# A change to a kernel

A Trainium2 kernel in raw Bass for eight cores. Each change is traced through the code before it is run; then its result is given, and at the end why.

## The reference

~~~python
import numpy as np
import jax
import jax.numpy as jnp
def _softmax(x, axis=-1):
    return jax.nn.softmax(x, axis=axis)
def _gelu(x):
    return jax.nn.gelu(x, approximate=True)
def _silu(x):
    return jax.nn.silu(x)
def _sigmoid(x):
    return jax.nn.sigmoid(x)
def _layernorm(x, axis=-1, eps=1e-5):
    m = jnp.mean(x, axis=axis, keepdims=True)
    v = jnp.var(x, axis=axis, keepdims=True)
    return (x - m) / jnp.sqrt(v + eps)
def _scatter_add(tgt, idx, src, axis=0):
    return tgt.at[idx].add(src)
def _segment_sum(src, seg, n):
    return jax.ops.segment_sum(src, seg, n)
kernel_name = 'mk_conv_preact_d2_conv_nhwc384_e50372'
def setup_inputs(seed: int = 0):
    np.random.seed(seed)
    _w = jnp.asarray
    def _rec_inputs():
        import jax
        import jax.numpy as jnp
        _gk = jax.random.key(seed)
        x = -0.000357 + 1 * jax.random.normal(jax.random.fold_in(_gk, 1), (16, 56, 56, 384), jnp.float32)
        return x
    x = _rec_inputs()
    def _L0_conv_setup():
        import jax, jax.numpy as jnp
        import numpy as np
        SHIFT_SIZE = 5
        PAD = SHIFT_SIZE // 2
        def _shift_list(pad, C):
            base = list(range(-pad, pad + 1)) + list(range(pad - 1, -pad, -1))
            n = C // len(base) + 1
            return (base * n)[:C]
        def cycle_shift_vertical(x, pad):
            B, C, H, W = x.shape
            shifts = jnp.array(_shift_list(pad, C))
            padded = jnp.pad(x, ((0, 0), (0, 0), (pad, pad), (0, 0)))
            row_idx = pad + jnp.arange(H)[None, :] - shifts[:, None]
            return jnp.take_along_axis(padded, row_idx[None, :, :, None], axis=2)
        key = jax.random.key(seed)
        ks = jax.random.split(key, 11)
        B, H, W, C = (16, 56, 56, 384)
        Cq = C // 4
        s = lambda k, shp, fan: jax.random.normal(k, shp, jnp.float32) * (1.0 / np.sqrt(fan))
        return {'x': jax.random.normal(ks[0], (B, H, W, C), jnp.float32), 'w_h': s(ks[1], (C, C), C), 'b_h': jnp.zeros((C,), jnp.float32), 'w_c': s(ks[2], (C, C), C), 'b_c': jnp.zeros((C,), jnp.float32), 'w_r1': s(ks[3], (C, Cq), C), 'b_r1': jnp.zeros((Cq,), jnp.float32), 'w_r2': s(ks[4], (Cq, 3 * C), Cq), 'b_r2': jnp.zeros((3 * C,), jnp.float32), 'w_p': s(ks[5], (C, C), C), 'b_p': jnp.zeros((C,), jnp.float32)}
    _L0_conv_all = _L0_conv_setup()
    _L0_conv_in = {k: v for k, v in _L0_conv_all.items() if k in ('w_h', 'b_h', 'w_c', 'b_c', 'w_r1', 'b_r1', 'w_r2', 'b_r2', 'w_p', 'b_p', )}
    del _L0_conv_all
    def _L1_conv_setup():
        import jax, jax.numpy as jnp
        import numpy as np
        WINDOW = (1, 5, 20)
        FILL = 1.0
        def box_sum(x, axis, w):
            if w == 1:
                return x
            lo = w // 2
            hi = w - lo - 1
            xm = jnp.moveaxis(x, axis, -1)
            shp = xm.shape
            xr = xm.reshape(-1, 1, shp[-1])
            k = jnp.ones((1, 1, w), x.dtype)
            y = jax.lax.conv_general_dilated(xr, k, window_strides=(1,), padding=[(lo, hi)])
            return jnp.moveaxis(y.reshape(shp), -1, axis)
        key = jax.random.key(seed)
        x = jax.random.normal(key, (2, 256, 256, 384), dtype=jnp.float32)
        return {'x': x}
    _L1_conv_all = _L1_conv_setup()
    _L1_conv_in = {k: v for k, v in _L1_conv_all.items() if k in ()}
    del _L1_conv_all
    return {
        "x": x,
        "L0_conv_w_h": _L0_conv_in["w_h"],
        "L0_conv_b_h": _L0_conv_in["b_h"],
        "L0_conv_w_c": _L0_conv_in["w_c"],
        "L0_conv_b_c": _L0_conv_in["b_c"],
        "L0_conv_w_r1": _L0_conv_in["w_r1"],
        "L0_conv_b_r1": _L0_conv_in["b_r1"],
        "L0_conv_w_r2": _L0_conv_in["w_r2"],
        "L0_conv_b_r2": _L0_conv_in["b_r2"],
        "L0_conv_w_p": _L0_conv_in["w_p"],
        "L0_conv_b_p": _L0_conv_in["b_p"],
    }
def reference(x, L0_conv_w_h, L0_conv_b_h, L0_conv_w_c, L0_conv_b_c, L0_conv_w_r1, L0_conv_b_r1, L0_conv_w_r2, L0_conv_b_r2, L0_conv_w_p, L0_conv_b_p):
    import jax
    import jax.numpy as jnp
    def _L0_conv_ref(x, w_h, b_h, w_c, b_c, w_r1, b_r1, w_r2, b_r2, w_p, b_p):
        import jax, jax.numpy as jnp
        import numpy as np
        SHIFT_SIZE = 5
        PAD = SHIFT_SIZE // 2
        def _shift_list(pad, C):
            base = list(range(-pad, pad + 1)) + list(range(pad - 1, -pad, -1))
            n = C // len(base) + 1
            return (base * n)[:C]
        def cycle_shift_vertical(x, pad):
            B, C, H, W = x.shape
            shifts = jnp.array(_shift_list(pad, C))
            padded = jnp.pad(x, ((0, 0), (0, 0), (pad, pad), (0, 0)))
            row_idx = pad + jnp.arange(H)[None, :] - shifts[:, None]
            return jnp.take_along_axis(padded, row_idx[None, :, :, None], axis=2)
        B, H, W, C = x.shape
        xs = cycle_shift_vertical(jnp.transpose(x, (0, 3, 1, 2)), PAD)
        xs = jnp.transpose(xs, (0, 2, 3, 1))
        x_h = xs @ w_h + b_h
        x_w = x_h
        x_c = x @ w_c + b_c
        a = jnp.mean(x_h + x_w + x_c, axis=(1, 2))
        a = jax.nn.gelu(a @ w_r1 + b_r1, approximate=False) @ w_r2 + b_r2
        a = a.reshape(B, C, 3).transpose(2, 0, 1)
        a = jax.nn.softmax(a, axis=0)[:, :, None, None, :]
        out = x_h * a[0] + x_w * a[1] + x_c * a[2]
        return out @ w_p + b_p
    def _L1_conv_ref(x):
        import jax, jax.numpy as jnp
        import numpy as np
        WINDOW = (1, 5, 20)
        FILL = 1.0
        def box_sum(x, axis, w):
            if w == 1:
                return x
            lo = w // 2
            hi = w - lo - 1
            xm = jnp.moveaxis(x, axis, -1)
            shp = xm.shape
            xr = xm.reshape(-1, 1, shp[-1])
            k = jnp.ones((1, 1, w), x.dtype)
            y = jax.lax.conv_general_dilated(xr, k, window_strides=(1,), padding=[(lo, hi)])
            return jnp.moveaxis(y.reshape(shp), -1, axis)
        w0, w1, w2 = WINDOW
        s = box_sum(box_sum(x, 1, w0), 2, w1)
        num = box_sum(s * s, 3, w2)
        d = box_sum(box_sum(box_sum(x * x, 1, w0), 2, w1), 3, w2)
        c0 = box_sum(jnp.ones((x.shape[1],), x.dtype), 0, w0)
        c1 = box_sum(jnp.ones((x.shape[2],), x.dtype), 0, w1)
        norm = c0[:, None] * c1[None, :]
        denum = d * norm[None, :, :, None]
        return jnp.nan_to_num(num / denum, nan=FILL)
    def _gn(v, G=32, eps=1e-5):
        B_, H_, W_, C_ = v.shape
        g = v.reshape(B_, H_, W_, G, C_ // G)
        m = jnp.mean(g, axis=(1, 2, 4), keepdims=True)
        s = jnp.var(g, axis=(1, 2, 4), keepdims=True)
        return ((g - m) / jnp.sqrt(s + eps)).reshape(v.shape)
    def _ln_c(v, eps=1e-6):
        m = jnp.mean(v, axis=-1, keepdims=True)
        s = jnp.var(v, axis=-1, keepdims=True)
        return (v - m) / jnp.sqrt(s + eps)
    def _ln_t(v, eps=1e-5):
        m = jnp.mean(v, axis=-1, keepdims=True)
        s = jnp.var(v, axis=-1, keepdims=True)
        return (v - m) / jnp.sqrt(s + eps)
    def _to_tokens(v):
        B_, H_, W_, C_ = v.shape
        return v.reshape(B_, H_ * W_, C_)
    def _from_tokens(t, like):
        return t.reshape(like.shape)
    x = x + _L0_conv_ref(_gn(x), L0_conv_w_h, L0_conv_b_h, L0_conv_w_c, L0_conv_b_c, L0_conv_w_r1, L0_conv_b_r1, L0_conv_w_r2, L0_conv_b_r2, L0_conv_w_p, L0_conv_b_p)
    x = x + _L1_conv_ref(_gn(x))
    return x
_drawn_inputs = setup_inputs
def setup_inputs(seed=0):
    import zlib
    import numpy as np
    out = dict(_drawn_inputs(seed))
    spreads = {'L0_conv_b_h': (0.0, 0.1),
     'L0_conv_b_c': (0.0, 0.1),
     'L0_conv_b_r1': (0.0, 0.523),
     'L0_conv_b_r2': (0.0, 0.1),
     'L0_conv_b_p': (0.0, 0.1)}
    factors = {}
    for name, (base, spread) in spreads.items():
        noise = np.random.default_rng([zlib.crc32(name.encode()), seed]).standard_normal(out[name].shape)
        drawn = base * np.exp(spread * noise) if base else spread * noise
        out[name] = jnp.asarray(drawn.astype(out[name].dtype))
    for name, factor in factors.items():
        out[name] = (out[name] * factor).astype(out[name].dtype)
    return out
~~~

## The kernel

This version passes the check below. Parts that the changes do not touch are left out, as marked.

~~~python
import numpy as np
import concourse.bass as bass
from concourse import mybir
from contextlib import ExitStack
WINDOW_W, WINDOW_C = 5, 20
LOW, HIGH = WINDOW_C // 2, WINDOW_C - WINDOW_C // 2 - 1
SHIFT_PERIOD = 8
SHIFTS = (-2, -1, 0, 1, 2, 1, 0, -1)
MOVED = tuple(r for r in range(SHIFT_PERIOD) if SHIFTS[r])
STILL = tuple(r for r in range(SHIFT_PERIOD) if not SHIFTS[r])
GROUPS = 32
EPS = 1e-5
TINY = 2.0 ** -63
P = 128
CORES = 8
ERF_TOP = (-2.72614225801306e-10, 2.77068142495902e-08, -2.10102402082508e-06, -5.69250639462346e-05,
           -7.34990630326855e-04, -2.95459980854025e-03, -1.60960333262415e-02)
ERF_LOW = (0.0, 0.0, -1.45660718464996e-05, -2.13374055278905e-04, -1.68282697438203e-03,
           -7.37332916720468e-03, -1.42647390514189e-02)
def geometry(shape):
    B, H, W, C = shape
    g = dict(B=B, H=H, W=W, C=C, KT=C // P, NPX=H * W, ROWS=8)
    g["PITCH"] = W + 2
    g["CHUNKS"] = H // g["ROWS"]
    g["CPX"] = g["ROWS"] * W
    return g
def edge_rows(C):
    KT, rows, at = C // P, [], 0
    for k in range(KT - 1):
        rows.append((k, P - LOW, LOW, at))
        at += LOW
    for k in range(1, KT):
        rows.append((k, 0, HIGH, at))
        at += HIGH
    return rows, at
def channel_slabs(C):
    KT, each = C // P, P // SHIFT_PERIOD
    def block(t, r):
        return [t * P + q * SHIFT_PERIOD + r for q in range(each)]
    last = [block(KT - 1, r) for r in MOVED]
    more = SHIFT_PERIOD - len(MOVED)
    slabs = [sum([block(t, r) for r in MOVED] + last[more * t:more * (t + 1)], []) for t in range(KT - 1)]
    rest = sum(last[more * (KT - 1):], [])
    return slabs, rest, [c for c in range(C) if c % SHIFT_PERIOD in STILL]
def constant_blob(g):
    C, KT, W, H = g["C"], g["KT"], g["W"], g["H"]
    blobs, at = ([], []), {}
    def put(name, a, blob=0):
        full = np.zeros((P, a.shape[1]), np.float32)
        full[:a.shape[0]] = a
        n = sum(b.shape[1] for b in blobs[blob])
        blobs[blob].append(full)
        at[name] = (n, n + a.shape[1])
# ... lines 54 to 60 left out
    slabs, rest, _ = channel_slabs(C)
# ... lines 62 to 67 left out
    rows, _ = edge_rows(C)
    for m in range(KT):
        edge = np.zeros((P, P))
# ... lines 71 to 92 left out
    def __init__(self, eng, sem, per_image, image):
        self.eng, self.sem, self.per, self.base, self.k = eng, sem, per_image, per_image * image, 0
    def __call__(self, ins):
        self.k += 1
        ins.then_inc(self.sem, 1)
    def settle(self):
        self.eng.wait_ge(self.sem, self.base + self.k)
    def then(self, ins):
        self(ins)
        self.settle()
    def end(self):
        assert self.k == self.per, (self.k, self.per)
def build(nc, g, at, xP, whT, whsT, wcT, w_p, w_r1, w_r2, vecs, blob, ones, outP):
    f32, f16, bf16 = mybir.dt.float32, mybir.dt.float16, mybir.dt.bfloat16
    ALU, ACT, AX = mybir.AluOpType, mybir.ActivationFunctionType, mybir.AxisListType
    B, H, W, C, KT, NPX = (g[k] for k in ("B", "H", "W", "C", "KT", "NPX"))
    ROWS, CHUNKS, CPX, PITCH = (g[k] for k in ("ROWS", "CHUNKS", "CPX", "PITCH"))
    assert B == 2
    CQ = w_r1.shape[1]
    BANK = 512
    HALO = 2 * W
    SLAB = ROWS * PITCH
    LEAD = WINDOW_W
    ROW = LEAD + SLAB
    WS = 64.0
    GM = KT * CHUNKS
    NF = 2 * KT
    SLOT = (0, 1, 2, 0, 1, 2, 1)
    SLOTS = 3
    USES = [SLOT.count(s) for s in range(SLOTS)]
    slabs, rest, still = channel_slabs(C)
    FULL, REST = len(slabs), len(rest)
    REST_K = 3 * REST
    NH = FULL * P + REST_K
    EACH = P // SHIFT_PERIOD
    STILL_AT, STILL_STEP = STILL[0], STILL[1] - STILL[0]
    XG0, XG1, XH, XA = 14, 15, 12, 10
    READS = ((0, 1, 2, 3, 4, 5, 6), (6, 5, 4, 0, 1, 2, 3))
    STAGED = (4, 5, 6)
    EDGES, EDGE_N = edge_rows(C)
    LOWROW = P // 2
    EDGE_K = LOWROW + EDGE_N
    x_v = xP.rearrange("b n p (t q) -> b n p t q", t=KT)
    out_v = outP.rearrange("b n p (t q) -> b n p t q", t=KT)
    ctx = ExitStack()
    with ctx:
        def sb(name, shape, dt=f32):
            return ctx.enter_context(nc.sbuf_tensor(name, shape, dt))
        def sem(name):
            return ctx.enter_context(nc.semaphore(name))
        cst = sb("cst", [P, blob.shape[1]])
        one16 = sb("one16", [P, 2 * ones.shape[1]], bf16)
        parts = dict(wh=KT * (NH + len(still)), wcc=2 * KT * C, wp16=KT * C, wr2=KT * P * 3, r_h=KT * CQ, r_c=KT * CQ)
        arena = sb("arena", [P, sum(parts.values())])
        def part_of_arena(name):
            a = 0
            for other, n in parts.items():
                if other == name:
                    return arena[:, a:a + n]
                a += n
# ... lines 153 to 171 left out
        x1 = sb("x1", [P, CHUNKS, KT, ROW])
        x1_flat = x1[:, :, :, :].rearrange("p c t n -> p (c t n)")
# ... lines 174 to 177 left out
        edge = sb("edge", [P, 2, 2, SLAB])
        def ratio_rows(flat):
            return flat.rearrange("p (t n) -> p t n", t=KT)
        ratios = [ratio_rows(a) for a in (
            w16[:, 0, :, :, :].rearrange("p f k c -> p (f k c)").bitcast(f32)[:, 0:KT * ROW],
            xin[:, :, :, :].rearrange("p s t q -> p (s t q)")[:, 0:KT * ROW],
            stg_flat[:, KT * SLAB:KT * (SLAB + ROW)])]
# ... lines 185 to 226 left out
        lost = sb("lost", [P, KT])
        bias2 = sb("bias2", [P, KT])
        tinyc = sb("tinyc", [P, 1])
        ps_m = [ctx.enter_context(nc.psum_tensor(f"ps_m{s}", [P, BANK], f32)) for s in range(2)]
        ps_num = [ctx.enter_context(nc.psum_tensor(f"ps_num{s}", [P, BANK], f32)) for s in range(KT)]
        ps_den = [ctx.enter_context(nc.psum_tensor(f"ps_den{s}", [P, BANK], f32)) for s in range(2)]
        ps_p = ctx.enter_context(nc.psum_tensor("ps_p", [P, BANK], f32))
        fold_ps = [*ps_num, *ps_den]
        spare_edge = sh[:, :, :, :].rearrange("p s k n -> p (s k n)")
        E_N = 2 * SLAB
        second = ratio_rows(spare_edge[:, 4 * E_N:4 * E_N + 2 * KT * ROW].bitcast(f32))
        def squares(done):
            return second if done >= CHUNKS and (done - CHUNKS) % 2 == 0 else xq
        def squares_last(done):
            return max((d + 1 for d in range(done) if squares(d) is squares(done)), default=0)
# ... lines 242 to 246 left out
        def buffer(done):
            return buffers[done % 2 if done < CHUNKS else (2, 3, 1, 0)[(done - CHUNKS) % 4]]
        def window_sums(done):
            return buffer(done)[0][:, 0, :, :] if done < CHUNKS else image1_sums[done - CHUNKS]
        def last_use(done):
            return max((d for d in range(done) if buffer(d)[0] is buffer(done)[0]), default=None)
        def lent(t, start, n, parts=P):
            return x1_flat[0:parts, t * NPX + start:t * NPX + start + n]
        def by_tile(a):
            return a.rearrange("p (t n) -> p t n", t=KT)
        wh_in, wp_in = (by_tile(lent(n, 0, KT * C)) for n in range(2))
        wr1 = by_tile(lent(0, 2 * KT * C, KT * CQ))
        def k(name, parts=P):
            a, b = at[name]
            return cst[0:parts, a:b]
        def k16(name):
            a, b = at[name]
            return one16[:, a:b]
# ... lines 265 to 271 left out
        def rows_of(a, lead):
            return a[:, lead:lead + SLAB].rearrange("p (r w) -> p r w", w=PITCH)[:, :, 0:W]
        def high(a):
            return a.bitcast(bf16).rearrange("p (n h) -> p n h", h=2)[:, :, 1]
        def windows(a):
            return a.rearrange("p (r w) -> p r w", w=PITCH)[:, :, WINDOW_W // 2:WINDOW_W // 2 + W]
        def shifted(eng, slot, times):
            eng.wait_ge(s_sh[slot], 16 * len(MOVES) * times)
            eng.wait_ge(s_shr[slot], 16 * len(REST_MOVES) * times)
        def folded(c):
            return (REST_K if c == FULL else P), (KT + c if c < KT else c - KT)
        def staged(img, d):
            return img > 0 and d in STAGED
        def x_chunk(img, d, part):
            if staged(img, d):
                return stg[:, STAGED.index(d), :, part, :]
            return hl[:, :, part, HALO + d * CPX:HALO + (d + 1) * CPX]
        def x_loaded(img, c):
            return xin[:, c % 2, :, :] if img else first_x[c]
        def x1_rows(kt, c):
            return rows_of(x1[:, c, kt, :], LEAD)
        def ratio_tile(done, n):
            return rows_of(ratio(done)[:, n, :], LEAD)
        def pixels(bank):
            return bank.rearrange("p (r w) -> p r w", w=W)
        def ratio(done):
            return ratios[done % len(ratios)]
        s_const = sem("small_const_loaded")
# ... lines 300 to 307 left out
        s_one = sem("zeros_and_ones_loaded")
# ... lines 309 to 359 left out
        s_me = sem("x1_written")
# ... lines 361 to 368 left out
        s_tap = sem("cut_windows_scaled")
        s_sq = sem("sums_squared")
        s_e = [sem(f"edges_copied{b}") for b in range(2)]
        s_el = sem("edges_low_written")
        s_den = sem("den_ready")
        s_num = sem("num_ready")
        s_ln = sem("log_written")
        s_rec = sem("reciprocal_written")
        s_rat = sem("ratio_written")
        s_st = [sem(f"x1_stored{c}") for c in range(CHUNKS)]
        s_acc = [sem(f"ratio_added{b}") for b in range(len(ratios))]
        s_last = sem("last_ratio_added")
        def wait(eng, s, value):
            if value > 0:
                eng.wait_ge(s, value)
        ROUND_READ = ("read:0 read:1 read:2 read:3 read:4 read:5 read:6 moments0 lost norm0 hidden gate bias",)
        ROUND_FOLD = ("fold:0 late:5 fold:1 late:6 fold:2 fold:3 fold:4 fold:5",)
        ROUND_FIRST = (
# ... lines 387 to 394 left out
        ROUND_BOTH = (
            "staged moments1 fold:0 fold:1 norm1 square:0 fold:2 fold:3 fix:0 fold:4 fold:5 clear ssq:0 energy:0 edges:0 "
            "square:1 project:0.0 keep:0.0 project:0.1 keep:0.1 fix:1 edge:0 energy:1 ssq:1 edges:1 project:0.2 keep:0.2 "
            "window:0@2",
        ) + tuple(
            f"tile:{c}.0 tile:{c}.1 tile:{c}.2 window:{c + 2} square:{c + 2} project:{c + 1}.0 keep:{c + 1}.0 "
            f"edge:{c + 1} fix:{c + 2} energy:{c + 2} project:{c + 1}.1 keep:{c + 1}.1 ssq:{c + 2} edges:{c + 2} "
            f"project:{c + 1}.2 keep:{c + 1}.2 window:{c + 1}@2"
            for c in range(CHUNKS - 1))
        LEFT = CHUNKS - 1
        ROUND_LAST = (
            f"moments1 tile:{LEFT}.0@1 norm1 square:0 fix:0 tile:{LEFT}.1@1 ssq:0 energy:0 edges:0 square:1 "
            f"tile:{LEFT}.2@1 fix:1 energy:1 ssq:1 edges:1 square:2 edge:0 fix:2",
        ) + tuple(f"energy:{c + 2} tile:{c}.0 ssq:{c + 2} edges:{c + 2} tile:{c}.1 tile:{c}.2 square:{c + 3} "
                  f"edge:{c + 1} fix:{c + 3}" for c in range(CHUNKS))
        BY_CHUNK = ("square", "window", "fix", "ssq", "energy", "edges", "edge", "tile")
        def items(words, i):
            for word in " ".join(words).split():
                word, _, img = word.partition("@")
                what, _, at_ = word.partition(":")
                c, _, n = at_.partition(".")
                c, n = int(c or 0), int(n or 0)
                if what not in BY_CHUNK or c < CHUNKS:
                    yield (what, c, n), int(img or i)
        def rounds(do):
            for words, i in ((ROUND_READ, -1), (ROUND_FOLD, 0), (ROUND_FIRST, 0), (ROUND_BOTH, 1), (ROUND_LAST, 2)):
                for it, img in items(words, i):
                    do(it, img)
        EARLY = 2
        BY_POOL = (0, 1, 2, 4)
        LATE = (5, 6)
        LAST_SLAB = [name for name in at if name.startswith("slab")][-1]
        block = ctx.enter_context(nc.Block())
        def shift(eng, i, c, moves, ready):
            same = [d for d in range(CHUNKS) if SLOT[d] == SLOT[c]]
            prev = [d for d in same if d < c]
            if prev:
                eng.wait_ge(s_mm, GM * i + KT * (prev[-1] + 1))
            elif i:
                eng.wait_ge(s_mm, GM * (i - 1) + KT * (same[-1] + 1))
            for place, row, parts, tiles, src_parts in moves:
                a = HALO + c * CPX - SHIFTS[place] * W
                eng.dma_start(sh[row:row + EACH, SLOT[c], parts, 2:2 + CPX],
                              hl[place:P:SHIFT_PERIOD, tiles, src_parts, a:a + CPX]).then_inc(ready[SLOT[c]], 16)
        MOVES, REST_MOVES = [], []
        for j, place in enumerate(MOVED):
# ... lines 441 to 468 left out
        def _(sp):
            def load_x(c):
                sp.dma_start(first_x[c], x_v[0, READS[0][c]]).then_inc(s_x0[c], 16)
            def load_w(dst, src, ready):
                sp.dma_start(dst, src.rearrange("(t p) n -> p t n", p=P)).then_inc(ready, 16)
            def load_ones(first, last, ready):
                a, b = at[first][0], at[last][1]
                sp.dma_start(one16[:, a:b].bitcast(f32), ones[:, a // 2:b // 2]).then_inc(ready, 16)
            for c in range(4):
                load_x(c)
            load_w(wh_in, whT, s_w)
            load_w(wr1, w_r1, s_w)
            load_x(4)
            small = at["small"][1]
            sp.dma_start(cst[:, 0:small], blob[:, 0:small]).then_inc(s_const, 16)
            sp.dma_start(vec[:, :], vecs).then_inc(s_vec, 16)
            for c in range(5, CHUNKS):
                load_x(c)
            load_ones("group00", LAST_SLAB, s_one)
            load_w(wc[:, :, :], wcT, s_wc)
            sp.dma_start(wr2, w_r2.rearrange("p (s n) -> p s n", s=3)).then_inc(s_w2, 16)
            load_w(wp_in, w_p, s_wp)
            load_w(wh[:, :, :], whsT, s_ws)
            sp.dma_start(cst[:, small:], blob[:, small:]).then_inc(s_big, 16)
            load_ones("edge0", f"edge{KT - 1}", s_edge)
            def do(it, i):
                what, c, n = it
                if what == "read" and i >= 0 and c + 2 < CHUNKS:
                    img = i + 1
                    sp.wait_ge(s_pf, CHUNKS * img + c + 1)
                    sp.dma_start(xin[:, c % 2, :, :], x_v[img, READS[img][c + 2]]).then_inc(s_x[c % 2], 16)
                elif what == "fold" and i == 0 and c == NF - 1:
                    sp.wait_ge(s_f, NF)
                    for r in range(2):
                        sp.dma_start(xin[:, r, :, :], x_v[1, READS[1][r]]).then_inc(s_x[r], 16)
                elif what == "staged":
                    sp.wait_ge(s_mm, GM * i)
                    for m, d in enumerate(STAGED):
                        a = HALO + d * CPX
                        sp.dma_start(hl[:, :, :, a:a + CPX], stg[:, m, :, :, :]).then_inc(s_stc, 16)
                elif what == "edges":
                    done = CHUNKS * (i - 1) + c
                    if i == B:
                        sp.wait_ge(s_zero, 3 + 1 + 2)
                    wait(sp, s_el, done - 1)
                    sp.wait_ge(s_sq, done + 1)
                    sp.wait_ge(s_tap, done + 1)
                    for kt, first, count, row in EDGES:
                        sp.dma_start(buffer(done)[1][row:row + count, :, :],
                                     buffer(done)[0][first:first + count, :, kt, :]).then_inc(s_e[done % 2], 16)
                elif what == "keep" and n == KT - 1:
                    sp.wait_ge(s_me, GM * i + KT * (c + 1))
                    sp.dma_start(out_v[i, c], x1[:, c, :, :]).then_inc(s_st[c], 16)
                shifts(sp, what, c, n, i, MOVES, s_sh)
            rounds(do)
            for c in range(CHUNKS):
                sp.wait_ge(s_st[c], 16 * B)
            for b in range(len(ratios)):
                sp.wait_ge(s_acc[b], 16 * len(range(b, CHUNKS * B - 1, len(ratios))))
            sp.wait_ge(s_last, 16 * KT)
        @block.gpsimd
        def _(pool):
            def clear_pads(a, done):
                nc.gpsimd.memset(a[:, :, 0:LEAD], 0.0).then_inc(done, 1)
                nc.gpsimd.memset(a[:, :, LEAD:ROW].rearrange("p m (r w) -> p m r w", w=PITCH)[:, :, :, W:PITCH],
                                 0.0).then_inc(done, 1)
            nc.gpsimd.memset(tinyc[:, :], TINY).then_inc(s_zero, 1)
            nc.gpsimd.memset(xq[:, :, :], 0.0).then_inc(s_zero, 1)
            nc.gpsimd.memset(edge[:, :, :, :], 0.0).then_inc(s_zero, 1)
            def do(it, i):
                what, c, n = it
                if what == "moments1" and i == B:
                    pool.wait_ge(s_mm, GM * B)
                    for free in [second, *(ed for _, ed in buffers[2:])]:
                        nc.gpsimd.memset(free, 0.0).then_inc(s_zero, 1)
                elif what == "clear":
                    pool.wait_ge(s_mm, GM)
                    pool.wait_ge(s_f, NF * B)
                    pool.wait_ge(s_stc, 16 * len(STAGED))
                    for r in ratios:
                        clear_pads(r, s_rz)
                elif what == "tile" and CHUNKS * (i - 1) + c == CHUNKS * B - 1:
                    done = CHUNKS * (i - 1) + c
                    pool.wait_ge(s_rat, KT * done + n + 1)
                    pool.wait_ge(s_st[c], 16 * i)
                    pool.dma_start(out_v[i - 1, c][:, n, :], ratio(done)[:, n, :], accum_op=ALU.add).then_inc(s_last, 16)
                elif what == "tile" and n == KT - 1:
                    done = CHUNKS * (i - 1) + c
                    pool.wait_ge(s_rat, KT * (done + 1))
                    pool.wait_ge(s_st[c], 16 * i)
                    pool.dma_start(out_v[i - 1, c], ratio(done), accum_op=ALU.add).then_inc(s_acc[done % len(ratios)], 16)
                elif what == "read" and i < 0:
                    if c in BY_POOL:
                        pool.wait_ge(s_hi, c + 1)
                        nc.gpsimd.tensor_tensor(x_chunk(0, READS[0][c], 1), first_x[c], x_chunk(0, READS[0][c], 0),
                                                ALU.subtract).then_inc(s_pl, 1)
                elif what == "gate" and i < 0:
                    pool.wait_ge(s_sR, 3)
                    pool.wait_ge(s_wlo, 1)
                    clear_pads(x1[:, :, :, :].rearrange("p c t n -> p (c t) n"), s_x1z)
                shifts(pool, what, c, n, i, REST_MOVES, s_shr)
            rounds(do)
        def rstd_start(act, s_v, s_l, s_r, var, lnv, rs, i):
            act.wait_ge(s_v, i + 1)
            nc.scalar.activation(lnv[:, :], var[:, :], ACT.Ln).then_inc(s_l, 1)
            act.wait_ge(s_l, i + 1)
            nc.scalar.activation(rs[:, :], lnv[:, :], ACT.Exp, scale=-0.5).then_inc(s_r, 1)
        @block.scalar
        def _(act):
            nc.scalar.preload_act_table_set("natural_log_exp_and_others")
            def branch(s, dst, f):
                act.wait_ge(s_sR, 1 + 2 * s)
                nc.scalar.activation(dst[:, :, :], by_tile(ps_num[s][:, 0:KT * CQ]), ACT.Copy,
                                     scale=f).then_inc(s_rw, 1)
            def do(it, i):
                what, c, n = it
                if what == "norm0":
# ... lines 586 to 588 left out
                    if img:
                        act.wait_ge(s_mm, GM * i + KT)
                        for s in range(SLOTS):
                            shifted(act, s, USES[s] * img)
# ... lines 593 to 671 left out
                elif what == "ssq":
                    done = CHUNKS * (i - 1) + c
                    act.wait_ge(s_fix, done + 1)
                    if i == B:
                        act.wait_ge(s_mm, GM * B)
                        if last_use(done) is not None:
                            act.wait_ge(s_num, KT * (last_use(done) + 1))
                    for kt in range(KT):
                        ins = nc.scalar.activation(buffer(done)[0][:, 0, kt, :], window_sums(done)[:, kt, :], ACT.Square,
                                                   bias=nb5[:, kt:kt + 1], scale=rs1[:, kt:kt + 1])
                    ins.then_inc(s_sq, 1)
                elif what == "tile":
                    done = CHUNKS * (i - 1) + c
                    m = KT * done + n
                    act.wait_ge(s_den, m + 1)
                    if n == 0:
                        if done == 0:
                            act.wait_ge(s_rz, len(ratios) * 2)
                        wait(act, s_acc[done % len(ratios)], 16 * (done // len(ratios)))
                    r = ratio_tile(done, n)
                    nc.scalar.activation(r, pixels(ps_den[m % 2][:, 0:CPX]), ACT.Ln, bias=tinyc[:, :],
                                         scale=float(WINDOW_W)).then_inc(s_ln, 1)
                    act.wait_ge(s_ln, m + 1)
                    nc.scalar.activation(r, r, ACT.Exp, scale=-1.0).then_inc(s_rec, 1)
            act.wait_ge(s_zero, 3)
            rounds(do)
        def newton(step, var, rs, tmp):
            step.then(nc.vector.tensor_tensor(tmp[:, :], rs[:, :], rs[:, :], ALU.mult))
            step.then(nc.vector.scalar_tensor_tensor(tmp[:, :], var[:, :], -0.5, tmp[:, :], ALU.mult, ALU.mult))
            step.then(nc.vector.scalar_tensor_tensor(rs[:, :], tmp[:, :], 1.5, rs[:, :], ALU.add, ALU.mult))
        @block.vector
        def _(dve):
            chains = {}
            def bias_sum():
                dve.wait_ge(s_vec, 16)
                nc.vector.tensor_scalar(bias2[:, :], cols[:, 0, :], 2.0, None, ALU.mult).then_inc(s_sRc, 1)
                dve.wait_ge(s_sRc, 1)
                nc.vector.tensor_tensor(bias2[:, :], bias2[:, :], cols[:, 1, :], ALU.add).then_inc(s_sRc, 1)
            def setup():
                dve.wait_ge(s_sR, 2)
                nc.vector.tensor_tensor(hconst[:, :], hc_ps, br1[:, :], ALU.add).then_inc(s_sRc, 1)
                dve.wait_ge(s_sRc, 3)
            def in_parts(step, mp):
                halves = high(mp[:, :, :, :].rearrange("p t k s -> p (t k s)")).rearrange(
                    "p (t k s) -> p t k s", k=3, s=2)
                step.then(nc.vector.tensor_tensor(mp[:, :, 1, :], mp[:, :, 0, :], halves[:, :, 0, :], ALU.subtract))
                return nc.vector.tensor_tensor(mp[:, :, 2, :], mp[:, :, 1, :], halves[:, :, 1, :], ALU.subtract)
            def joined(step, gs, ps, share):
                step.then(nc.vector.tensor_reduce(gs[:, :, :], ps.rearrange("p m (k s) -> p m s k", s=2), AX.X,
                                                  ALU.add))
                step.then(nc.vector.tensor_scalar(gs[:, :, :], gs[:, :, :], share, None, ALU.mult))
            def moments(step, st, mp, tmp):
                for kt in range(KT):
                    ins = nc.vector.bn_aggr(mp[:, kt, 0, :], st[:, kt, :, :].rearrange("p c s -> p (c s)"))
                step.then(ins)
                step.then(nc.vector.tensor_tensor(tmp[:, 0:KT], mp[:, :, 0, 0], mp[:, :, 0, 0], ALU.mult))
                step.then(nc.vector.tensor_tensor(mp[:, :, 0, 1], mp[:, :, 0, 1], tmp[:, 0:KT], ALU.add))
            def do(it, i):
# ... lines 730 to 938 left out
                elif what == "energy":
                    done = CHUNKS * (i - 1) + c
                    dve.wait_ge(s_q, done + 1)
                    if i == B:
                        dve.wait_ge(s_mm, GM * B)
                        if last_use(done) is not None:
                            dve.wait_ge(s_num, KT * (last_use(done) + 1))
                    for kt in range(KT):
                        nc.vector.tensor_tensor_scan(buffer(done)[0][:, 1, kt, :], squares(done)[:, kt, LEAD:ROW],
# ... lines 948 to 951 left out
                    for side in range(2):
                        a = WINDOW_W // 2 + side * (W - 2)
                        ins = nc.vector.tensor_tensor(
                            cut[:, :, :, a:a + 2], cut[:, :, :, a:a + 2],
                            k("taps")[:, 2 * side:2 * side + 2].unsqueeze(1).unsqueeze(1).to_broadcast(
                                [P, KT, ROWS, 2]), ALU.mult)
                    ins.then_inc(s_tap, 1)
                elif what == "edge":
                    done = CHUNKS * (i - 1) + c
                    dve.wait_ge(s_e[done % 2], 16 * len(EDGES) * (done // 2 + 1))
                    up, down = (buffer(done)[1][a:a + LOWROW, :, :].rearrange("p q n -> p (q n)") for a in (0, LOWROW))
                    nc.vector.tensor_tensor(high(down), up, high(up), ALU.subtract).then_inc(s_el, 1)
                elif what == "tile":
                    m = KT * (CHUNKS * (i - 1) + c) + n
                    dve.wait_ge(s_num, m + 1)
                    dve.wait_ge(s_rec, m + 1)
                    r = ratio_tile(CHUNKS * (i - 1) + c, n)
                    nc.vector.scalar_tensor_tensor(r, pixels(ps_num[n][:, 0:CPX]), TINY, r, ALU.add,
                                                   ALU.mult).then_inc(s_rat, 1)
            rounds(do)
        @block.tensor
        def _(pe):
            def group_moments(dst, mp, kinds):
                for q, (kind, m) in enumerate((kind, m) for kind in kinds for m in range(KT)):
                    near = [t for t in range(KT) if f"{kind}{t}{m}" in at]
                    for t in near:
                        last = nc.tensor.matmul(dst[:, q, :], k16(f"{kind}{t}{m}"),
                                                high(mp[:, t, :, :].rearrange("p k s -> p (k s)")),
                                                start=(t == near[0]), stop=(t == near[-1]))
                return last
            def branch(s, src):
                for n in range(KT):
                    for t in range(KT):
                        last = nc.tensor.matmul(ps_num[s][:, n * CQ:(n + 1) * CQ], src[:, t, n * P:(n + 1) * P],
                                                wr1[:, t, :], start=(t == 0), stop=(t == KT - 1))
                last.then_inc(s_sR, 1)
            def bank(done, n, q):
                return (ps_den[(KT * done + n) % 2] if q else ps_num[n])[:, 0:CPX]
            def own_channels(done, n, q):
                m = KT * done + n
                if q:
                    wait(pe, s_ln, m - 1)
                else:
                    wait(pe, s_rat, m - KT + 1)
                nc.tensor.matmul(bank(done, n, q), k("band32"), windows(buffer(done)[0][:, q, n, :]), start=True,
                                 stop=False)
            def near_channels(done, n, q):
                edges = buffer(done)[1]
                nc.tensor.matmul(bank(done, n, q), k16(f"edge{n}")[0:EDGE_K, :], windows(high(edges[0:EDGE_K, q, :])),
                                 start=False, stop=True).then_inc(s_den if q else s_num, 1)
            pe.wait_ge(s_w, 16 * 2)
            branch(0, wh_in)
            pe.wait_ge(s_sRc, 2)
            for t in range(KT):
                last = nc.tensor.matmul(hc_ps, wr1[:, t, :], bias2[:, t:t + 1], start=(t == 0), stop=(t == KT - 1))
            last.then_inc(s_sR, 1)
            def do(it, i):
                what, c, n = it
                if what == "norm0":
                    pe.wait_ge(s_one, 16)
                    pe.wait_ge(s_m0, i + 2)
                    group_moments(stat_ps, mp0, ("group", "slab")).then_inc(s_g0, 1)
                    if i < 0:
# ... lines 1015 to 1024 left out
                            last = nc.tensor.matmul(h_ps, r[:, t, :], hx[:, s, t:t + 1],
                                                    start=(s == 0 and t == 0), stop=(s == 1 and t == KT - 1))
                    last.then_inc(s_h, 1)
                elif what == "gate":
                    pe.wait_ge(s_gel, i + 2)
                    pe.wait_ge(s_w2, 16)
                    for m in range(KT):
                        for s in range(3):
                            last = nc.tensor.matmul(a_ps[:, m, s:s + 1], wr2[:, s, m * P:(m + 1) * P], gel[:, :],
                                                    start=True, stop=True)
                    last.then_inc(s_a, 1)
                elif what == "bias":
                    pe.wait_ge(s_wlo, 1)
                    pe.wait_ge(s_ca, XA * (i + 2))
                    for m in range(KT):
# ... lines 1040 to 1056 left out
                elif what == "project":
                    m = KT * c + n
                    wait(pe, s_me, GM * i + m - 1)
                    if n == 0:
                        nth = sum(1 for e in range(c) if SLOT[e] == SLOT[c])
# ... lines 1062 to 1082 left out
                elif what == "tile":
                    done = CHUNKS * (i - 1) + c
                    if n == 0:
                        pe.wait_ge(s_sq, done + 1)
                        pe.wait_ge(s_tap, done + 1)
                        if done == 0:
                            pe.wait_ge(s_fl, NF * B)
                            pe.wait_ge(s_big, 16)
                            pe.wait_ge(s_edge, 16)
                        for m in range(EARLY if done == CHUNKS else 0):
                            for q in (1, 0):
                                own_channels(done, m, q)
                        pe.wait_ge(s_el, done + 1)
                    for q in (1, 0):
                        if done != CHUNKS or n >= EARLY:
                            own_channels(done, n, q)
                        near_channels(done, n, q)
            rounds(do)
def kernel(x, L0_conv_w_h, L0_conv_b_h, L0_conv_w_c, L0_conv_b_c, L0_conv_w_r1, L0_conv_b_r1, L0_conv_w_r2,
           L0_conv_b_r2, L0_conv_w_p, L0_conv_b_p):
    import concourse.bacc as bacc
    from concourse.bass_utils import run_bass_kernel_spmd
    x = np.asarray(x)
    B, H, W, C = x.shape
    per = B // CORES
    g = geometry((per, H, W, C))
    (blob, ones), at = constant_blob(g)
    n, KT, q = g["CHUNKS"], g["KT"], g["CPX"]
    xP = x.reshape(B, n, q, KT, P).transpose(0, 1, 4, 3, 2).reshape(B, n, P, KT * q)
    slabs, rest, still = channel_slabs(C)
    in_slabs = np.array(sum(slabs, []) + 3 * rest + still)
    b_r1 = np.asarray(L0_conv_b_r1)
    vecs = [np.asarray(b).reshape(KT, P).T for b in (L0_conv_b_h, L0_conv_b_c, L0_conv_b_p)]
    vecs += [np.asarray(L0_conv_b_r2).reshape(KT, P, 3).transpose(1, 0, 2).reshape(P, KT * 3)]
    vecs += [np.pad(b_r1, (0, P - len(b_r1)))[:, None]]
    vecs = np.concatenate(vecs, 1)
    shared = dict(whT=np.asarray(L0_conv_w_h).T, whsT=np.asarray(L0_conv_w_h)[in_slabs].T,
                  wcT=np.asarray(L0_conv_w_c).T, w_p=L0_conv_w_p, w_r1=L0_conv_w_r1,
                  w_r2=np.asarray(L0_conv_w_r2).reshape(-1, C, 3).transpose(0, 2, 1).reshape(-1, 3 * C),
                  vecs=vecs, blob=blob, ones=ones)
    shared = {name: np.ascontiguousarray(a) for name, a in shared.items()}
    cores = [dict(xP=np.ascontiguousarray(xP[c * per:(c + 1) * per]), **shared) for c in range(CORES)]
    nc = bacc.Bacc("TRN2", target_bir_lowering=False, num_devices=CORES)
    args = {name: nc.dram_tensor(f"in_{name}", a.shape, mybir.dt.from_np(a.dtype), kind="ExternalInput").ap()
            for name, a in cores[0].items()}
    row = WINDOW_W + g["ROWS"] * g["PITCH"]
    args["outP"] = nc.dram_tensor("out_xP", (per, n, P, KT * row), mybir.dt.float32, kind="ExternalOutput").ap()
    build(nc, g, at, **args)
    arrays = [{f"in_{name}": a for name, a in one.items()} for one in cores]
    done = run_bass_kernel_spmd(nc, arrays, core_ids=list(range(CORES))).results
    outP = np.concatenate([done[c]["out_xP"] for c in range(CORES)], axis=0).reshape(B, n, P, KT, row)
    outP = outP[..., WINDOW_W:].reshape(B, n, P, KT, g["ROWS"], g["PITCH"])[..., :W]
    return np.ascontiguousarray(outP.transpose(0, 1, 4, 5, 3, 2)).reshape(B, H, W, C)
~~~

## The check

Each version is built for the chip and then run in the instruction-level simulator with its race detector on. The run must end, and the outputs must be finite and agree with the reference within bounds. A version can fail by a data race, a semaphore race, a deadlock, NaN or inf, wrong values, a read of memory that it has not written, or a refusal by the build. The simulator fills memory that was never written with NaN and refuses most reads of bytes that still belong to an earlier tile. The race detector takes semaphore waits and drains, with what follows from them, as order. Queue order serves between TensorE's matmuls and transposes, except in the row-tile case below; on another engine it does not order a compute instruction's write after an earlier compute instruction's read, whatever the distance. It also counts as data races, when nothing orders them, two engines on one PSUM bank and 32-partition quadrant, reads included; two matmuls from different row tiles of one tiling mode into one bank and quadrant; and two Pool instructions in which different Q7 cores both read or both write the same 16 partitions, the cores being counted from each operand's start partition. A wait on an engine's compute instruction covers its earlier compute instructions. Most reads of SBUF or PSUM bytes last written under another tensor's name are refused, padding included.

## Change 1, to the kernel above

~~~diff
--- before.py
+++ after.py
@@ -227,9 +227,12 @@
         lost = sb("lost", [P, KT])
         bias2 = sb("bias2", [P, KT])
         tinyc = sb("tinyc", [P, 1])
-        ps_m = [ctx.enter_context(nc.psum_tensor(f"ps_m{s}", [P, BANK], f32)) for s in range(2)]
-        ps_num = [ctx.enter_context(nc.psum_tensor(f"ps_num{s}", [P, BANK], f32)) for s in range(KT)]
-        ps_den = [ctx.enter_context(nc.psum_tensor(f"ps_den{s}", [P, BANK], f32)) for s in range(2)]
+        ps_md = ctx.enter_context(nc.psum_tensor("ps_md", [P, 4, BANK], f32))
+        ps_nums = ctx.enter_context(nc.psum_tensor("ps_nums", [P, KT, BANK], f32))
+        ps_m = [ps_md[:, s, :] for s in range(2)]
+        ps_den = [ps_md[:, 2 + s, :] for s in range(2)]
+        ps_num = [ps_nums[:, s, :] for s in range(KT)]
+        ps_dens = ps_md[:, 1:1 + KT, :]
         ps_p = ctx.enter_context(nc.psum_tensor("ps_p", [P, BANK], f32))
         fold_ps = [*ps_num, *ps_den]
         spare_edge = sh[:, :, :, :].rearrange("p s k n -> p (s k n)")
@@ -292,6 +295,10 @@
             return rows_of(x1[:, c, kt, :], LEAD)
         def ratio_tile(done, n):
             return rows_of(ratio(done)[:, n, :], LEAD)
+        def ratio_all(done):
+            return ratio(done)[:, :, LEAD:ROW].rearrange("p t (r w) -> p t r w", w=PITCH)[:, :, :, 0:W]
+        def all_pixels(banks):
+            return banks[:, :, 0:CPX].rearrange("p t (r w) -> p t r w", w=W)
         def pixels(bank):
             return bank.rearrange("p (r w) -> p r w", w=W)
         def ratio(done):
@@ -395,19 +402,20 @@
         ROUND_BOTH = (
             "staged moments1 fold:0 fold:1 norm1 square:0 fold:2 fold:3 fix:0 fold:4 fold:5 clear ssq:0 energy:0 edges:0 "
             "square:1 project:0.0 keep:0.0 project:0.1 keep:0.1 fix:1 edge:0 energy:1 ssq:1 edges:1 project:0.2 keep:0.2 "
-            "window:0@2",
+            "window:0@2 project:1.0 keep:1.0 project:1.1 keep:1.1 project:1.2 keep:1.2 window:1@2 edge:1",
         ) + tuple(
-            f"tile:{c}.0 tile:{c}.1 tile:{c}.2 window:{c + 2} square:{c + 2} project:{c + 1}.0 keep:{c + 1}.0 "
-            f"edge:{c + 1} fix:{c + 2} energy:{c + 2} project:{c + 1}.1 keep:{c + 1}.1 ssq:{c + 2} edges:{c + 2} "
-            f"project:{c + 1}.2 keep:{c + 1}.2 window:{c + 1}@2"
-            for c in range(CHUNKS - 1))
-        LEFT = CHUNKS - 1
+            f"tile:{c}.0 tile:{c}.1 tile:{c}.2 window:{c + 2} square:{c + 2} project:{c + 2}.0 keep:{c + 2}.0 "
+            f"fix:{c + 2} energy:{c + 2} project:{c + 2}.1 keep:{c + 2}.1 ssq:{c + 2} edges:{c + 2} "
+            f"project:{c + 2}.2 keep:{c + 2}.2 window:{c + 2}@2 edge:{c + 2}"
+            for c in range(CHUNKS - 2))
+        LEFT = CHUNKS - 2
         ROUND_LAST = (
-            f"moments1 tile:{LEFT}.0@1 norm1 square:0 fix:0 tile:{LEFT}.1@1 ssq:0 energy:0 edges:0 square:1 "
-            f"tile:{LEFT}.2@1 fix:1 energy:1 ssq:1 edges:1 square:2 edge:0 fix:2",
-        ) + tuple(f"energy:{c + 2} tile:{c}.0 ssq:{c + 2} edges:{c + 2} tile:{c}.1 tile:{c}.2 square:{c + 3} "
-                  f"edge:{c + 1} fix:{c + 3}" for c in range(CHUNKS))
-        BY_CHUNK = ("square", "window", "fix", "ssq", "energy", "edges", "edge", "tile")
+            f"moments1 tile:{LEFT}.0@1 tile:{LEFT}.1@1 norm1 square:0 tile:{LEFT}.2@1 tile:{LEFT + 1}.0@1 fix:0 fix:1 "
+            f"energy:0 ssq:0 edges:0 square:1 tile:{LEFT + 1}.1@1 tile:{LEFT + 1}.2@1 energy:1 ssq:1 edges:1 square:2 "
+            f"edge:0 fix:2",
+        ) + tuple(f"energy:{c + 2} dens:{c} nums:{c} logs:{c} edge:{c + 1} ssq:{c + 2} edges:{c + 2} ratio:{c} "
+                  f"fix:{c + 3} square:{c + 3}" for c in range(CHUNKS))
+        BY_CHUNK = ("square", "window", "fix", "ssq", "energy", "edges", "edge", "tile", "dens", "nums", "logs", "ratio")
         def items(words, i):
             for word in " ".join(words).split():
                 word, _, img = word.partition("@")
@@ -420,7 +428,6 @@
             for words, i in ((ROUND_READ, -1), (ROUND_FOLD, 0), (ROUND_FIRST, 0), (ROUND_BOTH, 1), (ROUND_LAST, 2)):
                 for it, img in items(words, i):
                     do(it, img)
-        EARLY = 2
         BY_POOL = (0, 1, 2, 4)
         LATE = (5, 6)
         LAST_SLAB = [name for name in at if name.startswith("slab")][-1]
@@ -547,16 +554,22 @@
                     pool.wait_ge(s_stc, 16 * len(STAGED))
                     for r in ratios:
                         clear_pads(r, s_rz)
-                elif what == "tile" and CHUNKS * (i - 1) + c == CHUNKS * B - 1:
-                    done = CHUNKS * (i - 1) + c
-                    pool.wait_ge(s_rat, KT * done + n + 1)
-                    pool.wait_ge(s_st[c], 16 * i)
-                    pool.dma_start(out_v[i - 1, c][:, n, :], ratio(done)[:, n, :], accum_op=ALU.add).then_inc(s_last, 16)
                 elif what == "tile" and n == KT - 1:
                     done = CHUNKS * (i - 1) + c
                     pool.wait_ge(s_rat, KT * (done + 1))
                     pool.wait_ge(s_st[c], 16 * i)
                     pool.dma_start(out_v[i - 1, c], ratio(done), accum_op=ALU.add).then_inc(s_acc[done % len(ratios)], 16)
+                elif what == "ratio":
+                    done = CHUNKS * (i - 1) + c
+                    pool.wait_ge(s_st[c], 16 * i)
+                    if c < CHUNKS - 1:
+                        pool.wait_ge(s_rat, GM + KT * (c + 1))
+                        pool.dma_start(out_v[i - 1, c], ratio(done),
+                                       accum_op=ALU.add).then_inc(s_acc[done % len(ratios)], 16)
+                    for kt in range(KT if c == CHUNKS - 1 else 0):
+                        pool.wait_ge(s_rat, GM + KT * c + kt + 1)
+                        pool.dma_start(out_v[i - 1, c][:, kt, :], ratio(done)[:, kt, :],
+                                       accum_op=ALU.add).then_inc(s_last, 16)
                 elif what == "read" and i < 0:
                     if c in BY_POOL:
                         pool.wait_ge(s_hi, c + 1)
@@ -692,6 +705,15 @@
                     nc.scalar.activation(r, pixels(ps_den[m % 2][:, 0:CPX]), ACT.Ln, bias=tinyc[:, :],
                                          scale=float(WINDOW_W)).then_inc(s_ln, 1)
                     act.wait_ge(s_ln, m + 1)
+                    nc.scalar.activation(r, r, ACT.Exp, scale=-1.0).then_inc(s_rec, 1)
+                elif what == "logs":
+                    done = CHUNKS * (i - 1) + c
+                    act.wait_ge(s_den, KT * (done + 1))
+                    act.wait_ge(s_acc[done % len(ratios)], 16 * (done // len(ratios)))
+                    r = ratio_all(done)
+                    nc.scalar.activation(r, all_pixels(ps_dens), ACT.Ln, bias=tinyc[:, :],
+                                         scale=float(WINDOW_W)).then_inc(s_ln, 1)
+                    act.wait_ge(s_ln, GM + c + 1)
                     nc.scalar.activation(r, r, ACT.Exp, scale=-1.0).then_inc(s_rec, 1)
             act.wait_ge(s_zero, 3)
             rounds(do)
@@ -968,6 +990,14 @@
                     r = ratio_tile(CHUNKS * (i - 1) + c, n)
                     nc.vector.scalar_tensor_tensor(r, pixels(ps_num[n][:, 0:CPX]), TINY, r, ALU.add,
                                                    ALU.mult).then_inc(s_rat, 1)
+                elif what == "ratio":
+                    done = CHUNKS * (i - 1) + c
+                    dve.wait_ge(s_num, KT * (done + 1))
+                    dve.wait_ge(s_rec, GM + c + 1)
+                    for n in range(KT):
+                        r = ratio_tile(done, n)
+                        nc.vector.scalar_tensor_tensor(r, pixels(ps_num[n][:, 0:CPX]), TINY, r, ALU.add,
+                                                       ALU.mult).then_inc(s_rat, 1)
             rounds(do)
         @block.tensor
         def _(pe):
@@ -986,12 +1016,14 @@
                                                 wr1[:, t, :], start=(t == 0), stop=(t == KT - 1))
                 last.then_inc(s_sR, 1)
             def bank(done, n, q):
-                return (ps_den[(KT * done + n) % 2] if q else ps_num[n])[:, 0:CPX]
+                if q:
+                    return (ps_dens[:, n, :] if done >= CHUNKS else ps_den[(KT * done + n) % 2])[:, 0:CPX]
+                return ps_num[n][:, 0:CPX]
             def own_channels(done, n, q):
                 m = KT * done + n
-                if q:
+                if done < CHUNKS and q:
                     wait(pe, s_ln, m - 1)
-                else:
+                elif done < CHUNKS:
                     wait(pe, s_rat, m - KT + 1)
                 nc.tensor.matmul(bank(done, n, q), k("band32"), windows(buffer(done)[0][:, q, n, :]), start=True,
                                  stop=False)
@@ -999,16 +1031,21 @@
                 edges = buffer(done)[1]
                 nc.tensor.matmul(bank(done, n, q), k16(f"edge{n}")[0:EDGE_K, :], windows(high(edges[0:EDGE_K, q, :])),
                                  start=False, stop=True).then_inc(s_den if q else s_num, 1)
+            def keep_busy(times, a):
+                for _ in range(times):
+                    nc.tensor.matmul(ps_m[0][:, 0:CPX], a[:, 0:P], a[:, P:P + CPX], start=True, stop=True)
             pe.wait_ge(s_w, 16 * 2)
             branch(0, wh_in)
+            keep_busy(10, x1_flat[:, 0:C].bitcast(bf16))
             pe.wait_ge(s_sRc, 2)
             for t in range(KT):
                 last = nc.tensor.matmul(hc_ps, wr1[:, t, :], bias2[:, t:t + 1], start=(t == 0), stop=(t == KT - 1))
             last.then_inc(s_sR, 1)
+            pe.wait_ge(s_one, 16)
+            keep_busy(8, one16)
             def do(it, i):
                 what, c, n = it
                 if what == "norm0":
-                    pe.wait_ge(s_one, 16)
                     pe.wait_ge(s_m0, i + 2)
                     group_moments(stat_ps, mp0, ("group", "slab")).then_inc(s_g0, 1)
                     if i < 0:
@@ -1025,6 +1062,8 @@
                             last = nc.tensor.matmul(h_ps, r[:, t, :], hx[:, s, t:t + 1],
                                                     start=(s == 0 and t == 0), stop=(s == 1 and t == KT - 1))
                     last.then_inc(s_h, 1)
+                    if i < 0:
+                        keep_busy(10, one16)
                 elif what == "gate":
                     pe.wait_ge(s_gel, i + 2)
                     pe.wait_ge(s_w2, 16)
@@ -1033,6 +1072,8 @@
                             last = nc.tensor.matmul(a_ps[:, m, s:s + 1], wr2[:, s, m * P:(m + 1) * P], gel[:, :],
                                                     start=True, stop=True)
                     last.then_inc(s_a, 1)
+                    if i < 0:
+                        keep_busy(8, one16)
                 elif what == "bias":
                     pe.wait_ge(s_wlo, 1)
                     pe.wait_ge(s_ca, XA * (i + 2))
@@ -1089,14 +1130,29 @@
                             pe.wait_ge(s_fl, NF * B)
                             pe.wait_ge(s_big, 16)
                             pe.wait_ge(s_edge, 16)
-                        for m in range(EARLY if done == CHUNKS else 0):
-                            for q in (1, 0):
-                                own_channels(done, m, q)
                         pe.wait_ge(s_el, done + 1)
                     for q in (1, 0):
-                        if done != CHUNKS or n >= EARLY:
-                            own_channels(done, n, q)
+                        own_channels(done, n, q)
                         near_channels(done, n, q)
+                elif what == "dens":
+                    done = CHUNKS * (i - 1) + c
+                    pe.wait_ge(s_tap, done + 1)
+                    if c == 0:
+                        pe.wait_ge(s_me, GM * B)
+                    pe.wait_ge(s_ln, GM + c)
+                    for n in range(KT):
+                        own_channels(done, n, 1)
+                    pe.wait_ge(s_el, done + 1)
+                    for n in range(KT):
+                        near_channels(done, n, 1)
+                elif what == "nums":
+                    done = CHUNKS * (i - 1) + c
+                    pe.wait_ge(s_sq, done + 1)
+                    pe.wait_ge(s_rat, GM + KT * c)
+                    for n in range(KT):
+                        own_channels(done, n, 0)
+                    for n in range(KT):
+                        near_channels(done, n, 0)
             rounds(do)
 def kernel(x, L0_conv_w_h, L0_conv_b_h, L0_conv_w_c, L0_conv_b_c, L0_conv_w_r1, L0_conv_b_r1, L0_conv_w_r2,
            L0_conv_b_r2, L0_conv_w_p, L0_conv_b_p):
~~~

### Trace

1. The diff, in order.
   - PSUM: `ps_m` and `ps_den` become slices of the four-bank `ps_md`, `ps_num` slices of `ps_nums`. `ps_dens` is banks 1 to 3 of `ps_md`.
   - Helpers: `ratio_all` and `all_pixels` build [P, 3, 8, 56] views.
   - Rounds: image-1 projection runs one chunk earlier. The last round gets `dens`, `nums`, `logs` and `ratio`. `EARLY` goes.
   - Pool: the last-image accumulating stores move to `ratio` (`s_acc`, `s_last`).
   - Scalar: `logs` (`s_ln`, `s_rec`). Vector: `ratio` (`s_rat`).
   - Tensor: `bank` and `own_channels` change, `dens` and `nums` are new, and `keep_busy` writes `ps_m[0]` at four places. The `s_one` wait moves earlier.

2. Does PSUM still fit? With C=384, KT=3. Banks are 4 + 3 + 1 = 8, each 512 fp32, which is 2 KiB. CPX = 8*56 = 448 columns fit one bank. All users now share the names `ps_md` and `ps_nums`, so no name changes between writer and reader.

3. Is bank 1 (`ps_m[1]`) free for `dens:0`? GM = 3*7 = 21. `pe.wait_ge(s_me, GM * B)` asks for 42, the count after image 1's last keep (21*1 + 21). Banks 2 and 3 held tiles 19 and 20 of image 0, whose logs are covered by `pe.wait_ge(s_ln, GM + c)` with 21. The first trip closes. For c=3 the wait is 24, after `logs:2`. For c=6 it is 27, after `logs:5`.

4. Do the counts of the new items agree? `s_ln` is 21 after image 0's tiles and then rises by one per chunk, so `act.wait_ge(s_ln, GM + c + 1)` names the chunk's own Ln. `s_rec` follows the same count, and Vector waits GM+c+1. `s_den` and `s_num` still rise by three: done 7 needs 24, done 10 needs 33, done 13 needs 42. `s_rat` reaches 21 + 3(c+1). `nums:c` waits 21+3c, so Vector has finished reading `ps_nums` for the previous chunk.

5. Does the ratio buffer come free? Done 7 uses slot 1 and waits `s_acc[1] >= 32`, from done 1 and 4. Done 13 uses slot 1 and waits 64, from 1, 4, 7 and 10. The final waits are 16*5, 16*4 and 16*4 over done 0 to 12, and `s_last` gets three stores for done 13. These agree.

6. Is the wide Ln legal? Scalar may read PSUM, and the Trainium skill's advanced page states that trn2 allows several banks to be read by one instruction. The output row is `ratio(done)[:, :, 5:469]`, 464 = 8*58, cut to 56 columns, so four dimensions. Pads were cleared by `clear_pads(r, s_rz)`, and `done == 0` waited for it.

7. Can the last round lock? In trip c, Vector runs energy c+2, edge c+1, ratio c, fix c+3. Energy for done 9+c needs the sums of done 5+c finished: c=0 needs `s_num` 18, c=1 needs 21, c=2 needs 24, all from earlier items. Edge c+1 needs edges c+1, which needs ssq c+1, in the Scalar queue one trip earlier (in the prelude for c=0). `dens:c` needs edge c, issued in the earlier trip or the prelude. `ratio:c` needs `logs:c`, which needs only `dens:c` and earlier stores. No cycle among printed waits.

8. Is the prelude sound? `fix:1` now precedes `square:1`. The bodies of fix and square are left out. If fix 1 waits for square 1, Scalar still reaches square 1 after ssq 0, which needs only fix 0, so no cycle arises from that.

9. Does image 1's earlier projection overwrite x1 too soon? `keep:{c+2}` now follows window and square of the same chunk, but precedes `fix:{c+2}`. Keep and fix bodies are left out, so the printed lines settle nothing against it. Edge semaphores: edges done+2 waits `s_el >= done+1`, after edge(done) consumed its wait, for both parities.

10. Are buffer overwrites ordered in image 0's last chunks? Vector's tile c waits `s_num`, then energy c+2 reuses buffer c%2. Scalar's ssq c+2 waits `s_fix`, issued by Vector after that tile. Edge copies wait `s_sq` and `s_tap`. This closes. In the last round the explicit `s_num` waits cover it.

11. Who writes what `keep_busy` reads from `one16`? Columns 0 to 575. Blob 1's first load runs from `group00` to the last slab, awaited by `pe.wait_ge(s_one, 16)`, and these are finite constants. The exact offsets sit in the partly hidden `constant_blob`. The SP queue issues that load without waiting on Tensor, so the moved wait does not block.

12. Does `keep_busy` disturb a bank? It writes `ps_m[0]` only before the first projection, on the same queue. The placement of `hc_ps`, `stat_ps`, `h_ps` and `a_ps` is left out. No printed reader of `ps_m[0]` exists in that period.

13. What does the first `keep_busy` read? `keep_busy(10, x1_flat[:, 0:C].bitcast(bf16))` takes 768 bf16 values per partition from 384 fp32 words of `wh_in` and uses columns 0 to 575. The bytes are loaded: `load_w(wh_in, whT, s_w)` and `pe.wait_ge(s_w, 16 * 2)`. Pool's clearing of x1 waits `s_sR` 3, behind these matmuls, so the order holds.

14. Are those values finite as bf16? Elsewhere `high` selects only index 1 of each pair, the top half. Here the low halves enter too. `w_h` is a normal draw scaled by 1/sqrt(384), so its low 16 bits are mantissa bits, practically uniform. Bits 14 to 7 of the low half serve as the bf16 exponent and are all ones in about 1 of 256.

15. How many? Columns 0 to 575 hold 288 low halves in each of 128 partitions: 36,864 values, hence about 144 infinities or NaNs. Stationary columns 0 to 127 hold 64*128 = 8,192 of them, about 32 bad. Moving columns hold about 112. Each bad stationary value spoils a whole output row, and each bad moving value a whole column. The fp32 product in `ps_m[0]` therefore contains NaN on every schedule.

16. Does that NaN reach an output? The next use of the bank starts its group anew, and the Trainium skill's PSUM page states that a matmul with the first flag overwrites rather than adds. The stores would stay finite. The NaN does arise on the way, in an instruction's inputs and result.

17. Weighing. Counts, banks, buffers and queues close where printed. The certain event is the non-finite matmul from the fp32 weights read as bf16. The forecast is that this NaN or infinity on the way is met first. The doubt is whether a value that nothing consumes is held against the version. The hidden order of keep, fix and square is a lesser risk.

Verdict before the run: it produces NaN or inf (chance of passing: 45 in 100).

### Result

The version produced NaN or inf.

~~~text
NonfiniteError: x1 has 21 nan elements, 0.128173828125%
~~~

## Trying a fix

Steps 13 to 15 found it. The message's 0.128173828125% makes 21 NaNs one part of 16,384 = 128*128 elements of `x1`: the stationary `a[:, 0:P]` of `keep_busy(10, x1_flat[:, 0:C].bitcast(bf16))`, whose low fp32 halves are arbitrary bf16 patterns. The operand must hold only top halves.

~~~diff
--- before.py
+++ after.py
@@ -1037,5 +1037,5 @@
             pe.wait_ge(s_w, 16 * 2)
             branch(0, wh_in)
-            keep_busy(10, x1_flat[:, 0:C].bitcast(bf16))
+            keep_busy(10, high(x1_flat[:, 0:P + CPX]))
             pe.wait_ge(s_sRc, 2)
             for t in range(KT):
~~~

`high` picks the top half of each word, so finite weights stay finite in bf16. P + CPX = 576 words lie inside the 1,152 that `wh_in` loads, already awaited through `s_w`. The view keeps 576 columns, now at step 2. The other `keep_busy` calls read bf16 constants. The first fault may have hidden one in the left-out keep, square and fix bodies or in bank placement, which is the main doubt. Chance of passing: 70 in 100.

The patched version passed the check.

The run confirms that the top halves end the refusal, with the round, bank and semaphore changes intact; the patched version was not run on a chip. The patch cures the fault for the check and adds no wait. It gives up only the unit-step operand. "The operand must hold only top halves" is too strict: any finite operand of those columns would serve, such as the same words read as fp32.

## Why change 1 failed

The deciding rule comes from the message: a NaN in a matmul's operand is refused, even if nothing uses the product. Before the change these lines were safe because `branch(0, wh_in)` read the same weights as fp32, where they are finite.

No printed line reads the product. The later `keep_busy(8, one16)` writes the same 448 columns of `ps_m[0]` with `start=True`.

On a chip. Only the checker objects to this; by the code and the pages no harm to the result on a chip follows (not run).

The trace in hindsight. The forecast was right. Steps 14 and 15 decided it and hold: the bitcast exposes the low halves, and the counts recompute. Step 9 is too broad: only `keep:{c+2}.0` precedes `fix:{c+2}`, while `keep:{c+2}.1` and `keep:{c+2}.2` follow it. Step 8 is wrong that ssq 0 needs only fix 0: in the last round it also waits `act.wait_ge(s_mm, GM * B)`, a count that the projections queued earlier supply. Steps 8 and 9 rest on left-out bodies of fix, square and keep, and steps 11 and 12 on left-out blob offsets and bank views. The result settles step 17's doubt for this matmul: a NaN in its operand is held against the version, even if nothing uses the product. The patched version passed with the rest of the change intact, so no second fault showed there in the simulator.

To carry over. When filler matmuls read fp32 data through a bf16 bitcast, check which halves the view takes: low halves are arbitrary bit patterns, some NaN or infinity, and this check refuses a NaN among them even if the product is discarded.
